# A change to a kernel

A Trainium2 kernel in raw Bass. Each change is traced through the code before it is run; then its result is given, and at the end why.

## The kernel

This version passes the check below. Parts that the changes do not touch are left out, as marked.

~~~python
import math
from contextlib import ExitStack
import concourse.bass as bass
from concourse import mybir
F32 = mybir.dt.float32
BF16 = mybir.dt.bfloat16
I32 = mybir.dt.int32
F32R = mybir.dt.float32r
ALU = mybir.AluOpType
ACT = mybir.ActivationFunctionType
AX = mybir.AxisListType
ds = bass.ds
P = 128
B, T, D = 2, 1024, 512
TOK = B * T
KD = D // P
CH = 512
NCH = TOK // CH
NT = TOK // P
HD = 16
VD = 2 * HD
NH = D // VD
# ... lines 23 to 29 left out
FROWS = SROWS + 2
HALF = P // 2
STACK_LOADS = 2 * (len(Q_PART) + len(K_PART))
KT = T // P
QC = T // CH
QPC = CH // P
HEADS = B * NH
SBUF_ALIGN = 32
GT = 2
GROUPS = FT // GT
# ... lines 40 to 45 stand in the diff
MASKED = -1e30
ZERO_POINT = 128.0
PRING = 4
RING = 4
# ... lines 50 to 53 left out
PART_BUFFERS = 3
# ... lines 55 to 58 left out
        self.name, self.k_dims, self.v_dims, self.causal = name, k_dims, v_dims, causal
# ... lines 60 to 62 left out
        tiles = list(range(self.q_tiles + self.k_tiles))
# ... lines 64 to 76 left out
        later = [x[1] for x in self.items[self.items.index(("shift", 0)):] if x[0] == "unit"]
# ... lines 78 to 118 left out
        for _ in range(HEADS):
# ... lines 120 to 147 left out
L0 = Layer("l0", D, D, False, "VUQWWPRSUWRQVQVVWRQRUUQWUUURRQWQURSQWWXURUVRQWUVRQVQWWRVRQSWWQVSPTTRVSWWWVQR",
           24, (4, 3))
L1 = Layer("l1", D // 4, D // 4, True, "PVRWSQVTQRVUVRWWWUUQRVQWRURWXQRUQUVWRUQVWUVURQRQWTQVRVUWWWQUV",
           20, (3, 2))
class Area:
    def __init__(self, ctx, nc, name, size):
        self.nc, self.name = nc, name
        self.offset = -(-nc.sbuf_base // SBUF_ALIGN) * SBUF_ALIGN
        self.whole = ctx.enter_context(nc.sbuf_tensor(name, [P, size], F32))
    def taken_by(self, user, shape, dtype, at=0):
        return self.nc.alloc_sbuf_tensor_at(f"{self.name}_{user}", shape, dtype, offset=self.offset + 4 * at)
class Split:
    def __init__(self, hi, lo):
        self.hi, self.lo = hi, lo
    def __getitem__(self, at):
        return Split(self.hi[at], self.lo[at])
def product(pe, out, terms, start=True, stop=True):
    passes = [x for lhs, rhs in terms for x in ((lhs.hi, rhs.hi), (lhs.hi, rhs.lo), (lhs.lo, rhs.hi))]
    for i, (lhs, rhs) in enumerate(passes):
        last = pe.matmul(out, lhs, rhs, start=start and i == 0, stop=stop and i == len(passes) - 1)
    return last
# ... lines 169 to 176 stand in the diff
    first_load = xT_d is not None
    attn = attn_area.whole
    with ExitStack() as ctx:
        sb = lambda n, s, d: ctx.enter_context(nc.sbuf_tensor(f"{L.name}_{n}", s, d))
        ps = lambda n, s, d: ctx.enter_context(nc.psum_tensor(f"{L.name}_{n}", s, d))
        sem = lambda n: ctx.enter_context(nc.semaphore(f"{L.name}_{n}"))
# ... lines 183 to 189 stand in the diff
        part = [[sb(f"part{r}{i}", [P, CH], F32R) for i in range(PARTS)] for r in range(PART_BUFFERS)]
        q = [early_q] + [xT.hi[:, 2 * (i % 2):2 * (i % 2) + 2, (i // 2) * T:(i // 2 + 1) * T] for i in range(PAIR_RING)]
# ... lines 192 to 214 left out
        stored = [sem(f"stored{r}") for r in range(PART_BUFFERS)]
# ... lines 216 to 218 left out
        scored, exped, masked, summed, out_copied = (sem("scored"), sem("exped"), sem("masked"), sem("summed"),
                                                     sem("out_copied"))
# ... lines 221 to 227 stand in the diff
            jobs += [(x_stage[:, i, 0:CH], xT[:, i, 0:CH], None) for i in range(KD)]
        qk_jobs = len(jobs)
# ... lines 230 to 319 left out
        def _(pool):
# ... lines 321 to 326 left out
            if first_load:
                for c in range(1, NCH):
                    pool.wait_ge(x_in[c], 16)
                    for i in range(KD):
                        at = (slice(None), i, slice(c * CH, (c + 1) * CH))
# ... lines 332 to 337 stand in the diff
                        off = L.steps[s][2]
                        part = prob[(n * S + s) % PRING][:, :, off:off + P]
# ... lines 340 to 350 stand in the diff
                if L.bank_at[item] >= RING:
                    pe.wait_ge(freed, L.bank_at[item] - RING + 1)
# ... lines 353 to 570 left out
def tile_pipeline(engine, *stages, written_out=WRITTEN_OUT):
    def step(i, par, live=lambda t: True):
        for lag, f in stages:
            if live(i - lag):
                f(i - lag, (par - lag) % 2)
    for i in range(written_out):
        step(i, i % 2, lambda t: t >= 0)
    if written_out < NT:
        with engine.Fori(0, (NT - written_out) // 2, 1) as j:
            for par in range(2):
# ... lines 581 to 642 stand in the diff
                dve.tensor_tensor(normed_T[par].lo[:, :, :], p_nT[:, par, :, :], normed_T[par].hi[:, :, :],
                                  ALU.subtract).then_inc(turned_lo, 1)
            def rest_of_y(t, par):
# ... lines 646 to 725 stand in the diff
        converted = pool.tensor_scalar(piece, piece.bitcast(I32), 1.0, -ZERO_POINT, ALU.mult, ALU.add)
        if done is not None:
            converted.then_inc(done, 1)
def ffn_group_loads(stage, weights, g):
    gate, up, down = weights
# ... lines 731 to 744 stand in the diff
                                               for a in (w[i].hi, w[i].lo)))
        wg, wu, wd = ([cut(i, part, k=k) for i in range(2)] for part, k in ((0, KD), (1, KD), (2, GT)))
# ... lines 747 to 750 left out
        stats = sb("stats", [P, QPC, 6], F32)
        mv = sb("mv", [P, QPC, 2], F32)
        std, rstd, offset = sb("std", [P, QPC], F32), sb("rstd", [P, QPC], F32), sb("offset", [P, QPC], F32)
        group_scales = [sb(f"group_scales{i}", [P, 2, GT], F32) for i in range(2)]
# ... lines 755 to 757 left out
        p_yT = p_d[:, 2:4, :].rearrange("p b (k n) -> p b k n", k=KD)
        loaded, w_in, w_real, w_scaled = sem("loaded"), sem("w_in"), sem("w_real"), sem("w_scaled")
        w_hi, w_lo, scales_ready = sem("w_hi"), sem("w_lo"), sem("scales_ready")
        g_done, u_done, silu_done = sem("g_done"), sem("u_done"), sem("silu_done")
        h_done, h_hi, h_lo = sem("h_done"), sem("h_hi"), sem("h_lo")
        d_done, added, stat1, stat2 = sem("d_done"), sem("added"), sem("stat1"), sem("stat2")
        std_done, rstd_done, offset_done, y_done = sem("std_done"), sem("rstd_done"), sem("offset_done"), sem("y_done")
        y_turned, y_hi, y_lo = sem("y_turned"), sem("y_hi"), sem("y_lo")
        block = ctx.enter_context(nc.Block())
# ... lines 767 to 774 left out
        def _(sp):
            def load(g, par):
                wait_from_first(sp, d_done, (g - 1) * (NCH * QPC))
                for dst, src in ffn_group_loads(stage[par], weights, g):
                    sp.dma_start(dst, src).then_inc(w_in, 16)
            for dst, src in loads:
                sp.dma_start(dst, src).then_inc(loaded, 16)
            load(1, 1)
            with sp.Fori(0, GROUPS // 2 - 1, 1) as j:
                for par in range(2):
                    load(2 * j + 2 + par, par)
            sp.wait_ge(loaded, 16 * len(loads))
            sp.wait_ge(w_in, 16 * 3 * (GROUPS - 1))
        @block.gpsimd
        def _(pool):
            for g in range(1, GROUPS):
                pool.wait_ge(w_in, 16 * 3 * g)
                convert_weights(pool, areas[g % 2], w_real)
        @block.tensor
        def _(pe):
# ... lines 795 to 804 left out
            def down(n, c, par, banks, turned=None):
                pe.wait_ge(h_lo, GT * n + GT)
                for t in range(QPC):
                    if turned is not None:
                        turn(turned * QPC + t)
                    wait_from_first(pe, added, n * QPC + t + 1 - banks)
# ... lines 811 to 813 left out
            def turn(u):
                pe.wait_ge(y_done, u + 1)
                wait_from_first(pe, y_lo, u - 1)
                for i in range(KD):
# ... lines 818 to 824 stand in the diff
                    if not (isinstance(g, int) and n == 0):
                        banks = 2 if isinstance(g, int) and g and c else QPC
                        turned = c - 2 if isinstance(g, int) and g and c >= 2 else None
# ... lines 828 to 833 left out
        def _(act):
            def gate_up(g, c, par):
                n = g * NCH + c
                for i in range(GT):
                    m = n * GT + i
                    act.wait_ge(g_done, m + 1)
                    if c == 0 and i == 0:
                        act.wait_ge(scales_ready, g + 1)
# ... lines 842 to 844 left out
                    act.wait_ge(h_done, m + 1)
# ... lines 846 to 855 stand in the diff
                act.wait_ge(stat2, (c + 1) * QPC)
                wait_from_first(act, rstd_done, c)
                act.activation(std[:, :], mv[:, :, 1], ACT.Sqrt, bias=C.eps[:, 0:1]).then_inc(std_done, 1)
                act.wait_ge(offset_done, c + 1)
                for t in range(QPC):
                    tile = x[:, c * QPC + t, :]
                    act.activation(tile, tile, ACT.Identity, bias=offset[:, t:t + 1], scale=rstd[:, t:t + 1]
                                   ).then_inc(y_done, 1)
            def y_value(c):
                for t in range(QPC):
                    u = c * QPC + t
                    act.wait_ge(y_turned, u + 1)
                    act.activation(xT.hi[:, :, u * P:(u + 1) * P], p_yT[:, t % 2, :, :], ACT.Copy).then_inc(y_hi, 1)
            def group(g, par):
                for c in range(NCH):
# ... lines 871 to 876 left out
                    else:
# ... lines 878 to 885 stand in the diff
            y_value(NCH - 1)
        @block.vector
        def _(dve):
# ... lines 889 to 917 left out
            def add(n, c, final=False, turned=None):
# ... lines 919 to 931 left out
                if final:
# ... lines 933 to 936 left out
                    dve.scalar_tensor_tensor(out=offset[:, :], in0=mv[:, :, 0], scalar=-1.0, in1=rstd[:, :],
                                             op0=ALU.mult, op1=ALU.mult).then_inc(offset_done, 1)
            def prepare(g, par, i):
                if i == 0:
                    wait_from_first(dve, silu_done, (g - 1) * (NCH * GT))
                    wait_from_first(dve, h_done, (g - 1) * (NCH * GT))
                    dve.tensor_copy(group_scales[par][:, :, :], scales[:, :, ds(g * GT, GT)]).then_inc(scales_ready, 1)
                if i == 2:
                    wait_from_first(dve, w_real, 3 * g)
                    for k in range(GT):
                        cols = slice(2 * GW + k * D, 2 * GW + (k + 1) * D)
# ... lines 948 to 954 stand in the diff
                last = isinstance(g, int) and g > 0
                for c in range(NCH):
                    n = g * NCH + c
                    gate_up(g, c, par)
                    if not (isinstance(g, int) and n == 0):
                        add(n - 1, (c - 1) % NCH, last and c > 0, c - 2 if last and c >= 2 else None)
# ... lines 961 to 1051 stand in the diff
    with ExitStack() as ctx:
        sb = lambda n, s, d: ctx.enter_context(nc.sbuf_tensor(f"set_{n}", s, d))
        sem = lambda n: ctx.enter_context(nc.semaphore(f"set_{n}"))
# ... lines 1055 to 1060 left out
        block = ctx.enter_context(nc.Block())
        @block.sync
        def _(sp):
            for dst, src in loads:
                sp.dma_start(dst, src).then_inc(rest_in, 16)
            for l in range(2):
                for e in range(2):
                    for f in range(2):
                        sp.dma_start(vec[:, l, e, f, :], lambdas[l][2 * e + f].partition_broadcast(P)
                                     ).then_inc(v_in, 16)
                for i in range(P // VD):
                    sp.dma_start(norm_w[i * VD:(i + 1) * VD, l:l + 1], norm_ws[l].unsqueeze(1)).then_inc(rest_in, 16)
            sp.wait_ge(rest_in, 16 * (len(loads) + 2 * (P // VD)))
        @block.gpsimd
        def _(pool):
            pool.memset(C.ident[:, :], 0.0).then_inc(blank, 1)
            pool.memset(C.eps[:, :], EPS).then_inc(blank, 1)
            pool.wait_ge(blank, 2)
            pool.affine_select(out=C.ident[:, :], in_=C.ident[:, :], compare_op=ALU.not_equal, fill=1.0, base=0,
                               pattern=[[-1, P]], channel_multiplier=1)
        @block.vector
        def _(dve):
            dve.wait_ge(v_in, 16 * 8)
            dve.tensor_tensor(prod[:, :, :, :], vec[:, :, :, 0, :], vec[:, :, :, 1, :], ALU.mult).then_inc(products, 1)
            dve.wait_ge(products, 1)
            dve.tensor_reduce(dots[:, :, :], prod[:, :, :, :], AX.X, ALU.add).then_inc(products, 1)
            dve.wait_ge(exps, 1)
            for l in range(2):
                dve.scalar_tensor_tensor(out=neg_lambda[l][:, :], in0=lam[:, l, 1:2], scalar=-LAMBDA_INIT,
                                         in1=lam[:, l, 0:1], op0=ALU.add, op1=ALU.subtract)
        @block.scalar
        def _(act):
            act.wait_ge(products, 2)
            act.activation(lam[:, :, :], dots[:, :, :], ACT.Exp).then_inc(exps, 1)
def program(nc, A, out):
    dram = lambda n, s, d: nc.dram_tensor(n, s, d, kind="Internal").ap()
    q_parts = [dram(f"q_parts{l}", (B * D // HD, PARTS * HD, T), F32) for l in range(2)]
    k_parts = [dram(f"k_parts{l}", (B * L.k_dims // HD, PARTS * HD, T), F32) for l, L in enumerate((L0, L1))]
    x0 = A["L0_attn_x"].rearrange("b t d -> (b t) d")
    out = out.rearrange("b t d -> (b t) d")
    with ExitStack() as ctx:
        sb = lambda n, s, d: ctx.enter_context(nc.sbuf_tensor(n, s, d))
        C = Constants()
        C.ident = sb("ident", [P, P], F32)
        C.eps = sb("eps", [P, 1], F32)
# ... lines 1106 to 1111 stand in the diff
        xT_rooms = [Area(ctx, nc, f"xT{i}", KD * TOK) for i in range(2)]
        xT = Split(*(room.taken_by("all", [P, KD, TOK], F32R) for room in xT_rooms))
        attn_area = Area(ctx, nc, "attn", NT * D)
        attn = attn_area.whole
        wo_area = Area(ctx, nc, "wo", KD * D)
        wo_stage = wo_area.whole[:, :].rearrange("p (k n) -> p k n", k=KD)
        by_k = lambda a: a.rearrange("(k p) n -> p k n", p=P)
        qkv0_w = [A[f"L0_attn_{w}_T"] for w in ("wq", "wk", "wv")]
        x_stage = x[:, :].rearrange("p (k n) -> p k n", k=KD)
        setup_phase(
            nc, C, [[A[f"L{l}_attn_lambda_{x}"] for x in ("q1", "k1", "q2", "k2")] for l in range(2)], neg_lambda,
            [A["L0_attn_subln_w"], A["L1_attn_ln_w"]], norm_w,
            [(attn[:, 0:KD * D].rearrange("p (k n) -> p k n", k=KD), by_k(qkv0_w[0])),
# ... lines 1125 to 1165 stand in the diff
         "L0_attn_subln_w", "L0_ffn_down_scale", "L1_attn_lambda_q1",
         "L1_attn_lambda_k1", "L1_attn_lambda_q2", "L1_attn_lambda_k2", "L1_attn_ln_w", "L1_ffn_scale_weight",
# ... lines 1168 to 1180 left out
    A = {name: nc.dram_tensor(f"in_{name}", a.shape, mybir.dt.from_np(a.dtype), kind="ExternalInput").ap()
         for name, a in arrays.items()}
# ... lines 1183 to 1186 left out
~~~

## The check

Each version is built for the chip and then run in the instruction-level simulator with its race detector on. The run must end, and the outputs must be finite and agree with the reference within bounds. A version can fail by a data race, a semaphore race, a deadlock, NaN or inf, wrong values, a read of memory that it has not written, or a refusal by the build. The simulator fills memory that was never written with NaN and refuses most reads of bytes that still belong to an earlier tile.

## Change 1, to the kernel above

~~~diff
--- before.py
+++ after.py
@@ -40,6 +40,9 @@
 GROUP_BUFFERS = 2
 H_SIZE = GROUP_BUFFERS * GT * CH
 WRITTEN_OUT = 6
+LAST_LAG = 6
+HALVINGS = VD.bit_length()
+MIX_WRITTEN_OUT = 8
 GW = KD * GT * P
 EPS = 1e-5
 LAMBDA_INIT = 0.8 - 0.6 * math.exp(-0.3 * 12)
@@ -169,8 +172,8 @@
 def wait_from_first(engine, semaphore, count):
     if not isinstance(count, int) or count > 0:
         engine.wait_ge(semaphore, count)
-def attention_phase(nc, L, xT, q_parts_d, k_parts_d, v_sb, attn_area, w_first, neg_lambda, C, early_q, early_k, loads, w_d=None,
-                    x_stage=None, xT_d=None):
+def attention_phase(nc, L, xT, q_parts_d, k_parts_d, v_sb, attn_area, w_first, neg_lambda, C, early_q, early_k, mean_sq, wo, norm_w,
+                    loads, w_d=None, x_stage=None, xT_d=None):
     S, U, KH, MT = len(L.steps), len(L.pairs), L.k_heads, L.q_tiles + L.k_tiles
     PAIRS = HEADS // 2
     widths = [D, L.k_dims, L.v_dims]
@@ -183,7 +186,7 @@
         w_at = [KD * sum(widths[:i]) for i in range(3)]
         staged = [attn_area.whole[:, w_first + at:w_first + at + KD * x].rearrange("p (k n) -> p k n", k=KD)
                   for at, x in zip(w_at, widths)]
-        w_area = Area(ctx, nc, f"{L.name}_w_hi", max(KD * sum(widths), PRING * 2 * CH + 2 * CH + 2 * QPC * VD))
+        w_area = Area(ctx, nc, f"{L.name}_w_hi", max(KD * sum(widths), PRING * 2 * CH + 2 * CH + 2 * QPC * VD + KT * VD))
         w = [Split(w_area.taken_by(f"w{n}", [P, KD, x], F32R, at),
                    attn_area.taken_by(f"{L.name}_w{n}_lo", [P, KD, x], F32R, w_first + at))
              for n, at, x in zip("qkv", w_at, widths)]
@@ -221,7 +224,9 @@
         filled, freed = sem("filled"), sem("freed")
         shift_made, shift_copied = sem("shift_made"), sem("shift_copied")
         out_recip, out_kept = sem("out_recip"), sem("out_kept")
-        loaded = sem("loaded")
+        loaded, squared, wo_ready = sem("loaded"), sem("squared"), sem("wo_ready")
+        squares = w_area.taken_by("squares", [P, KT, VD], F32, PRING * 2 * CH + 2 * CH + 2 * QPC * VD)
+        wo_stage, wo_split = wo
         block = ctx.enter_context(nc.Block())
         jobs = [(staged[0][:, i, :], w[0][:, i, :], None) for i in range(KD)]
         if first_load:
@@ -332,6 +337,34 @@
                         pool.tensor_copy(xT.hi[at], x_stage[at]).then_inc(pool_hi, 1)
                         pool.wait_ge(pool_hi, (c - 1) * KD + i + 1)
                         pool.tensor_tensor(xT.lo[at], x_stage[at], xT.hi[at], ALU.subtract).then_inc(pool_lo, 1)
+            def square(n):
+                tiles = attn[:, :].rearrange("p (t c) -> p t c", c=D)
+                rows = slice((n // NH) * KT, (n // NH + 1) * KT)
+                head = tiles[:, rows, (n % NH) * VD:(n % NH + 1) * VD]
+                pool.wait_ge(out_kept, QC * (n + 1))
+                if n:
+                    pool.wait_ge(squared, HALVINGS * n)
+                pool.tensor_tensor(squares[:, :, :], head, head, ALU.mult).then_inc(squared, 1)
+                for i in range(1, HALVINGS):
+                    width = VD >> i
+                    to = squares[:, :, 0:width] if width > 1 else mean_sq[:, rows, n % NH:n % NH + 1]
+                    pool.wait_ge(squared, HALVINGS * n + i)
+                    pool.tensor_tensor(to, squares[:, :, 0:width], squares[:, :, width:2 * width], ALU.add
+                                       ).then_inc(squared, 1)
+            def prepare_wo(step):
+                k, what = divmod(step, 3)
+                if step == 0:
+                    pool.wait_ge(loaded, 16 * len(loads))
+                elif step > 0:
+                    pool.wait_ge(wo_ready, step)
+                if what == 0:
+                    op = pool.tensor_scalar(wo_stage[:, k, :], wo_stage[:, k, :], norm_w, 1.0 - LAMBDA_INIT, ALU.mult,
+                                            ALU.mult)
+                elif what == 1:
+                    op = pool.tensor_copy(wo_split.hi[:, k, :], wo_stage[:, k, :])
+                else:
+                    op = pool.tensor_tensor(wo_split.lo[:, k, :], wo_stage[:, k, :], wo_split.hi[:, k, :], ALU.subtract)
+                op.then_inc(wo_ready, 1)
             for n in range(HEADS):
                 for s in range(S):
                     if diagonal(s):
@@ -340,11 +373,15 @@
                         pool.wait_ge(exped, 2 * (n * S + s + 1))
                         pool.affine_select(out=part, in_=part, compare_op=ALU.is_ge, fill=0.0, base=0,
                                            pattern=[[0, 2], [1, P]], channel_multiplier=-1).then_inc(masked, 1)
+                if n:
+                    square(n - 1)
+                if HEADS // 2 < n <= HEADS // 2 + 3 * KD:
+                    prepare_wo(n - HEADS // 2 - 1)
                 if n == 1:
                     pool.wait_ge(summed, 2 * S)
                     for dst, src in loads:
                         pool.dma_start(dst, src).then_inc(loaded, 16)
-            pool.wait_ge(loaded, 16 * len(loads))
+            square(HEADS - 1)
         @block.tensor
         def _(pe):
             def take_bank(item):
@@ -581,62 +618,121 @@
                 step(2 * j + (written_out + par), par)
     for i in range(NT, NT + max(lag for lag, _ in stages)):
         step(i, i % 2, lambda t: t < NT)
-def mix_phase(nc, name, attn, wo_area, norm_w, x, xT, C, loads, convert=None):
+class FirstGroup:
+    def __init__(self, area, hi, d_scale):
+        self.area, self.hi, self.d_scale = area, hi, d_scale
+class LastProduct:
+    def __init__(self, stage, w, scale, bias, out_d):
+        self.stage, self.w, self.scale, self.bias, self.out_d = stage, w, scale, bias, out_d
+def mix_phase(nc, name, attn, mean_sq, wo, x, xT, C, loads, first=None, last=None):
     with ExitStack() as ctx:
         sb = lambda n, s, d: ctx.enter_context(nc.sbuf_tensor(f"{name}_{n}", s, d))
         ps = lambda n, s, d: ctx.enter_context(nc.psum_tensor(f"{name}_{n}", s, d))
         sem = lambda n: ctx.enter_context(nc.semaphore(f"{name}_{n}"))
-        wo_stage = wo_area.whole[:, :].rearrange("p (k n) -> p k n", k=KD)
-        wo = Split(sb("wo_hi", [P, KD, D], F32R), wo_area.taken_by(f"{name}_wo_lo", [P, KD, D], F32R))
-        square = sb("square", [P, D], F32)
-        mean_sq = sb("mean_sq", [P, NH], F32)
-        rms = sb("rms", [P, NH], F32)
-        inv_rms = sb("inv_rms", [P, NH], F32)
+        inv_rms = sb("inv_rms", [P, NT, NH], F32)
         normed = [sb(f"normed{i}", [P, D], F32) for i in range(2)]
         normed_T = [Split(sb(f"normed_T{i}_hi", [P, KD, P], F32R), sb(f"normed_T{i}_lo", [P, KD, P], F32R))
                     for i in range(2)]
-        stats = sb("stats", [P, 6], F32)
-        mv = sb("mv", [P, 2], F32)
+        norms = 2 if last else 1
+        stats = [sb(f"stats{i}", [P, 6], F32) for i in range(norms)]
+        mv = [sb(f"mv{i}", [P, 2], F32) for i in range(norms)]
         idle = sb("idle", [P, 1], F32)
-        std, rstd, offset = sb("std", [P, 1], F32), sb("rstd", [P, 1], F32), sb("offset", [P, 1], F32)
+        std, rstd, offset = ([sb(f"{n}{i}", [P, 1], F32) for i in range(norms)] for n in ("std", "rstd", "offset"))
         p_nT = ps("p_nT", [P, 2, KD, P], F32)
         p_o = ps("p_o", [P, 2, D], F32)
         p_yT = ps("p_yT", [P, 2, KD, P], F32)
-        wo_scaled, wo_hi, wo_lo, loaded = sem("wo_scaled"), sem("wo_hi"), sem("wo_lo"), sem("loaded")
-        squared, summed, rooted, inverted, scaled = (sem("squared"), sem("summed"), sem("rooted"), sem("inverted"),
-                                                     sem("scaled"))
+        p_last = ps("p_last", [P, 2, D], F32)
+        loaded, rooted, inverted, scaled, prepared = (sem("loaded"), sem("rooted"), sem("inverted"), sem("scaled"),
+                                                      sem("prepared"))
         turned, turned_hi, turned_lo, projected = sem("turned"), sem("turned_hi"), sem("turned_lo"), sem("projected")
         added, stat1, stat2, std_done, rstd_done, offset_done, y_done = (
-            sem("added"), sem("stat1"), sem("stat2"), sem("std_done"), sem("rstd_done"), sem("offset_done"),
-            sem("y_done"))
+            [sem(f"{n}{i}") for i in range(norms)]
+            for n in ("added", "stat1", "stat2", "std_done", "rstd_done", "offset_done", "y_done"))
         y_turned, y_hi, y_lo = sem("y_turned"), sem("y_hi"), sem("y_lo")
+        if last:
+            last_done, biased, stored = sem("last_done"), sem("biased"), sem("stored")
         block = ctx.enter_context(nc.Block())
         tile = lambda t: x[:, ds(t, 1), :].squeeze(1)
+        @block.sync
+        def _(sp):
+            for dst, src in loads:
+                sp.dma_start(dst, src).then_inc(loaded, 16)
+            if last:
+                for t in range(NT):
+                    sp.wait_ge(y_done[1], t + 1)
+                    sp.dma_start(last.out_d[t * P:(t + 1) * P, :], x[:, t, :]).then_inc(stored, 16)
+                sp.wait_ge(stored, 16 * NT)
+            sp.wait_ge(loaded, 16 * len(loads))
         @block.gpsimd
         def _(pool):
-            for dst, src in loads:
-                pool.dma_start(dst, src).then_inc(loaded, 16)
-            pool.wait_ge(loaded, 16 * len(loads))
-            if convert is not None:
-                convert_weights(pool, convert)
+            def normalise_heads(t):
+                if t == 0:
+                    pool.wait_ge(inverted, 1)
+                if t >= 2:
+                    pool.wait_ge(turned, t - 1)
+                pool.tensor_tensor(normed[t % 2][:, :].rearrange("p (h w) -> p h w", w=VD),
+                                   attn[:, t * D:(t + 1) * D].rearrange("p (h w) -> p h w", w=VD),
+                                   inv_rms[:, t, :].unsqueeze(2).to_broadcast([P, NH, VD]), ALU.mult
+                                   ).then_inc(scaled, 1)
+            def prepare_first(i):
+                real, hi, lo = first.area.whole, first.hi, first.area.taken_by("first_lo", [P, 3 * GW], F32R)
+                if i == 0:
+                    pool.wait_ge(loaded, 16 * len(loads))
+                if i:
+                    pool.wait_ge(prepared, i)
+                if i < 3:
+                    piece = slice(i * GW, (i + 1) * GW)
+                    op = pool.tensor_scalar(real[:, piece], real[:, piece].bitcast(I32), 1.0, -ZERO_POINT, ALU.mult,
+                                            ALU.add)
+                elif i < 3 + GT:
+                    piece = slice(2 * GW + (i - 3) * D, 2 * GW + (i - 2) * D)
+                    op = pool.tensor_tensor(real[:, piece], real[:, piece], first.d_scale, ALU.mult)
+                elif i < 6 + GT:
+                    piece = slice((i - 3 - GT) * GW, (i - 2 - GT) * GW)
+                    op = pool.tensor_copy(hi[:, piece], real[:, piece])
+                else:
+                    piece = slice((i - 6 - GT) * CH, (i - 5 - GT) * CH)
+                    op = pool.tensor_tensor(lo[:, piece], real[:, piece], hi[:, piece], ALU.subtract)
+                op.then_inc(prepared, 1)
+            def prepare_last(i):
+                what, k = divmod(i, KD)
+                if i == 0:
+                    pool.wait_ge(loaded, 16 * len(loads))
+                if i:
+                    pool.wait_ge(prepared, i)
+                if what == 0:
+                    op = pool.tensor_tensor(last.stage[:, k, :], last.stage[:, k, :], last.scale, ALU.mult)
+                elif what == 1:
+                    op = pool.tensor_copy(last.w.hi[:, k, :], last.stage[:, k, :])
+                else:
+                    op = pool.tensor_tensor(last.w.lo[:, k, :], last.stage[:, k, :], last.w.hi[:, k, :], ALU.subtract)
+                op.then_inc(prepared, 1)
+            def add_bias(t):
+                pool.wait_ge(y_turned, t + 1)
+                pool.tensor_tensor(x[:, t, :], x[:, t, :], last.bias, ALU.add).then_inc(biased, 1)
+            pieces = (6 + GT + 3 * GW // CH) if first else 0
+            for t in range(NT + LAST_LAG):
+                if t < NT:
+                    normalise_heads(t)
+                if first and 2 <= t < NT:
+                    for i in range((t - 2) * pieces // (NT - 2), (t - 1) * pieces // (NT - 2)):
+                        prepare_first(i)
+                if last and 1 <= t <= LAST_LAG - 1:
+                    for i in range((t - 1) * 3 * KD // (LAST_LAG - 1), t * 3 * KD // (LAST_LAG - 1)):
+                        prepare_last(i)
+                if last and 0 <= t - LAST_LAG + 1 < NT:
+                    add_bias(t - LAST_LAG + 1)
         @block.vector
         def _(dve):
-            def invert(t, par):
-                dve.wait_ge(rooted, t + 1)
-                wait_from_first(dve, scaled, t)
-                dve.reciprocal(inv_rms[:, :], rms[:, :]).then_inc(inverted, 1)
-                dve.wait_ge(inverted, t + 1)
-                wait_from_first(dve, turned, t - 1)
-                dve.tensor_tensor(normed[par][:, :].rearrange("p (h w) -> p h w", w=VD),
-                                  attn[:, ds(t * D, D)].rearrange("p (h w) -> p h w", w=VD),
-                                  inv_rms[:, :].unsqueeze(2).to_broadcast([P, NH, VD]), ALU.mult).then_inc(scaled, 1)
-            def scalars(t, par):
-                dve.wait_ge(std_done, t + 1)
-                wait_from_first(dve, y_done, t)
-                dve.reciprocal(rstd[:, :], std[:, :]).then_inc(rstd_done, 1)
-                dve.wait_ge(rstd_done, t + 1)
-                dve.scalar_tensor_tensor(out=offset[:, :], in0=mv[:, 0:1], scalar=-1.0, in1=rstd[:, :],
-                                         op0=ALU.mult, op1=ALU.mult).then_inc(offset_done, 1)
+            def scalars(l):
+                def of(t, par):
+                    dve.wait_ge(std_done[l], t + 1)
+                    wait_from_first(dve, y_done[l], t)
+                    dve.reciprocal(rstd[l][:, :], std[l][:, :]).then_inc(rstd_done[l], 1)
+                    dve.wait_ge(rstd_done[l], t + 1)
+                    dve.scalar_tensor_tensor(out=offset[l][:, :], in0=mv[l][:, 0:1], scalar=-1.0, in1=rstd[l][:, :],
+                                             op0=ALU.mult, op1=ALU.mult).then_inc(offset_done[l], 1)
+                return of
             def rest_of_turned(t, par):
                 dve.wait_ge(turned_hi, t + 1)
                 wait_from_first(dve, projected, t - 1)
@@ -646,80 +742,82 @@
                 dve.wait_ge(y_hi, t + 1)
                 dve.tensor_tensor(xT.lo[:, :, ds(t * P, P)], p_yT[:, par, :, :], xT.hi[:, :, ds(t * P, P)],
                                   ALU.subtract).then_inc(y_lo, 1)
-            def mean_squares(t, par):
-                dve.wait_ge(squared, t + 1)
-                wait_from_first(dve, rooted, t)
-                dve.tensor_reduce(mean_sq[:, :], square[:, :].rearrange("p (h w) -> p h w", w=VD), AX.X,
-                                  ALU.add).then_inc(summed, 1)
-            def add(t, par):
-                dve.wait_ge(projected, t + 1)
-                dve.tensor_tensor(tile(t), p_o[:, par, :], tile(t), ALU.add).then_inc(added, 1)
-                dve.wait_ge(added, t + 1)
-                dve.memset(idle[:, :], 0.0)
-                dve.bn_stats(stats[:, :], tile(t)).then_inc(stat1, 1)
-                dve.wait_ge(stat1, t + 1)
-                wait_from_first(dve, offset_done, t)
-                dve.memset(idle[:, :], 0.0)
-                dve.bn_aggr(mv[:, :], stats[:, :]).then_inc(stat2, 1)
-            for k in range(KD):
-                dve.tensor_scalar(wo_stage[:, k, :], wo_stage[:, k, :], norm_w, 1.0 - LAMBDA_INIT, ALU.mult,
-                                  ALU.mult).then_inc(wo_scaled, 1)
-            for k in range(KD):
-                dve.wait_ge(wo_hi, k + 1)
-                dve.tensor_tensor(wo.lo[:, k, :], wo_stage[:, k, :], wo.hi[:, k, :], ALU.subtract).then_inc(wo_lo, 1)
-            tile_pipeline(dve, (1, invert), (4, scalars), (2, rest_of_turned), (6, rest_of_y), (0, mean_squares),
-                          (3, add))
+            def add(l):
+                def of(t, par):
+                    if l:
+                        dve.wait_ge(last_done, t + 1)
+                        dve.wait_ge(biased, t + 1)
+                    else:
+                        dve.wait_ge(projected, t + 1)
+                    p_sum = p_last if l else p_o
+                    dve.tensor_tensor(tile(t), p_sum[:, par, :], tile(t), ALU.add).then_inc(added[l], 1)
+                    dve.wait_ge(added[l], t + 1)
+                    dve.memset(idle[:, :], 0.0)
+                    dve.bn_stats(stats[l][:, :], tile(t)).then_inc(stat1[l], 1)
+                    dve.wait_ge(stat1[l], t + 1)
+                    wait_from_first(dve, offset_done[l], t)
+                    dve.memset(idle[:, :], 0.0)
+                    dve.bn_aggr(mv[l][:, :], stats[l][:, :]).then_inc(stat2[l], 1)
+                return of
+            dve.wait_ge(rooted, 1)
+            dve.reciprocal(inv_rms[:, :, :], inv_rms[:, :, :]).then_inc(inverted, 1)
+            later = ((LAST_LAG + 1, scalars(1)), (LAST_LAG, add(1))) if last else ()
+            tile_pipeline(dve, (3, scalars(0)), (1, rest_of_turned), (5, rest_of_y), (2, add(0)), *later,
+                          written_out=MIX_WRITTEN_OUT)
         @block.scalar
         def _(act):
-            def root(t, par):
-                act.wait_ge(summed, t + 1)
-                wait_from_first(act, inverted, t)
-                act.activation(rms[:, :], mean_sq[:, :], ACT.Sqrt, bias=C.eps[:, 0:1], scale=1.0 / VD
-                               ).then_inc(rooted, 1)
-            def deviation(t, par):
-                act.wait_ge(stat2, t + 1)
-                wait_from_first(act, rstd_done, t)
-                act.activation(std[:, :], mv[:, 1:2], ACT.Sqrt, bias=C.eps[:, 0:1]).then_inc(std_done, 1)
+            def deviation(l):
+                def of(t, par):
+                    act.wait_ge(stat2[l], t + 1)
+                    wait_from_first(act, rstd_done[l], t)
+                    act.activation(std[l][:, :], mv[l][:, 1:2], ACT.Sqrt, bias=C.eps[:, 0:1]).then_inc(std_done[l], 1)
+                return of
             def turned_value(t, par):
                 act.wait_ge(turned, t + 1)
                 wait_from_first(act, projected, t - 1)
                 act.activation(normed_T[par].hi[:, :, :], p_nT[:, par, :, :], ACT.Copy).then_inc(turned_hi, 1)
-            def squares(t, par):
-                wait_from_first(act, summed, t)
-                act.activation(square[:, :], attn[:, ds(t * D, D)], ACT.Square).then_inc(squared, 1)
-            def normalise(t, par):
-                act.wait_ge(offset_done, t + 1)
-                act.activation(tile(t), tile(t), ACT.Identity, bias=offset[:, 0:1], scale=rstd[:, 0:1]
-                               ).then_inc(y_done, 1)
+            def normalise(l):
+                def of(t, par):
+                    act.wait_ge(offset_done[l], t + 1)
+                    act.activation(tile(t), tile(t), ACT.Identity, bias=offset[l][:, 0:1], scale=rstd[l][:, 0:1]
+                                   ).then_inc(y_done[l], 1)
+                return of
             def y_value(t, par):
                 act.wait_ge(y_turned, t + 1)
                 act.activation(xT.hi[:, :, ds(t * P, P)], p_yT[:, par, :, :], ACT.Copy).then_inc(y_hi, 1)
-            for k in range(KD):
-                act.wait_ge(wo_scaled, k + 1)
-                act.activation(wo.hi[:, k, :], wo_stage[:, k, :], ACT.Copy).then_inc(wo_hi, 1)
-            tile_pipeline(act, (1, root), (4, deviation), (2, turned_value), (6, y_value), (0, squares),
-                          (4, normalise))
+            act.activation(inv_rms[:, :, :], mean_sq[:, :, :], ACT.Sqrt, bias=C.eps[:, 0:1], scale=1.0 / VD
+                           ).then_inc(rooted, 1)
+            later = ((LAST_LAG + 1, deviation(1)), (LAST_LAG + 1, normalise(1))) if last else ()
+            tile_pipeline(act, (3, deviation(0)), (1, turned_value), (5, y_value), (3, normalise(0)), *later,
+                          written_out=MIX_WRITTEN_OUT)
         @block.tensor
         def _(pe):
             def turn(t, par):
                 pe.wait_ge(scaled, t + 1)
                 wait_from_first(pe, turned_lo, t - 1)
                 for i in range(KD):
-                    last = pe.transpose(p_nT[:, par, i, :], normed[par][:, i * P:(i + 1) * P], C.ident[:, :])
-                last.then_inc(turned, 1)
+                    turning = pe.transpose(p_nT[:, par, i, :], normed[par][:, i * P:(i + 1) * P], C.ident[:, :])
+                turning.then_inc(turned, 1)
             def project(t, par):
                 pe.wait_ge(turned_lo, t + 1)
-                wait_from_first(pe, added, t - 1)
+                wait_from_first(pe, added[0], t - 1)
                 product(pe, p_o[:, par, :], [(normed_T[par][:, i, :], wo[:, i, :]) for i in range(KD)]
                         ).then_inc(projected, 1)
             def turn_y(t, par):
-                pe.wait_ge(y_done, t + 1)
+                pe.wait_ge(y_done[0], t + 1)
                 wait_from_first(pe, y_lo, t - 1)
                 for i in range(KD):
-                    last = pe.transpose(p_yT[:, par, i, :], x[:, t, i * P:(i + 1) * P], C.ident[:, :])
-                last.then_inc(y_turned, 1)
-            pe.wait_ge(wo_lo, KD)
-            tile_pipeline(pe, (3, project), (5, turn_y), (1, turn), written_out=NT)
+                    turning = pe.transpose(p_yT[:, par, i, :], x[:, t, i * P:(i + 1) * P], C.ident[:, :])
+                turning.then_inc(y_turned, 1)
+            def project_last(t, par):
+                if t == 0:
+                    pe.wait_ge(prepared, 3 * KD)
+                pe.wait_ge(y_lo, t + 1)
+                wait_from_first(pe, added[1], t - 1)
+                product(pe, p_last[:, par, :], [(xT[:, i, t * P:(t + 1) * P], last.w[:, i, :]) for i in range(KD)]
+                        ).then_inc(last_done, 1)
+            later = ((LAST_LAG, project_last),) if last else ()
+            tile_pipeline(pe, (2, project), (4, turn_y), (0, turn), *later, written_out=NT)
 def convert_weights(pool, area, done=None):
     for i in range(3):
         piece = area.whole[:, i * GW:(i + 1) * GW]
@@ -731,14 +829,14 @@
     cut = lambda i, **sizes: stage[:, i * GW:(i + 1) * GW].rearrange("p (k n) -> p k n", **sizes)
     return [(cut(0, k=KD), gate[:, :, ds(g * (GT * P), GT * P)]), (cut(1, k=KD), up[:, :, ds(g * (GT * P), GT * P)]),
             (cut(2, k=GT), down[:, ds(g * GT, GT), :])]
-def ffn_phase(nc, weights, areas, d_scale, room, scales, x, xT, C, loads):
+def ffn_phase(nc, weights, areas, first_hi, d_scale, room, scales, x, xT, C, loads):
     name = "ffn"
     with ExitStack() as ctx:
         sb = lambda n, s, d: ctx.enter_context(nc.sbuf_tensor(f"{name}_{n}", s, d))
         ps = lambda n, s, d: ctx.enter_context(nc.psum_tensor(f"{name}_{n}", s, d))
         sem = lambda n: ctx.enter_context(nc.semaphore(f"{name}_{n}"))
-        w = [Split(sb(f"w{i}_hi", [P, 3 * GW], F32R), area.taken_by("lo", [P, 3 * GW], F32R))
-             for i, area in enumerate(areas)]
+        w = [Split(hi, area.taken_by("lo", [P, 3 * GW], F32R))
+             for hi, area in zip((first_hi, sb("w1_hi", [P, 3 * GW], F32R)), areas)]
         stage = [area.whole[:, :].bitcast(I32) for area in areas]
         real = [area.whole[:, :] for area in areas]
         cut = lambda i, part, **sizes: Split(*(a[:, part * GW:(part + 1) * GW].rearrange("p (k n) -> p k n", **sizes)
@@ -818,7 +916,7 @@
                     last = pe.transpose(p_yT[:, u % 2, i, :], x[:, u, i * P:(i + 1) * P], C.ident[:, :])
                 last.then_inc(y_turned, 1)
             def group(g, par):
-                pe.wait_ge(w_lo, 3 * g + 3)
+                wait_from_first(pe, w_lo, 3 * g)
                 for c in range(NCH):
                     n = g * NCH + c
                     gate_up(n, c, par)
@@ -846,10 +944,9 @@
                     wait_from_first(act, d_done, (n - 1) * QPC)
                     act.activation(h.hi[:, c % 2, i, :], h_full[i % 2][:, :], ACT.Copy).then_inc(h_hi, 1)
             def prepare(g, par, i):
-                if not isinstance(g, int) or g:
-                    act.wait_ge(w_real, 3 * g + i - 2)
+                act.wait_ge(w_real, 3 * g + i - 2)
                 if i == 2:
-                    act.wait_ge(w_scaled, GT * g + GT)
+                    act.wait_ge(w_scaled, GT * g)
                 piece = slice(i * GW, (i + 1) * GW)
                 act.activation(w[par].hi[:, piece], real[par][:, piece], ACT.Copy).then_inc(w_hi, 1)
             def deviation(c):
@@ -878,8 +975,6 @@
                         for i in PREPARED[c]:
                             wait_from_first(act, d_done, g * NCH * QPC)
                             prepare(g + 1, 1 - par, i)
-            for i in range(3):
-                prepare(0, 0, i)
             over_groups(act, group)
             y_value(NCH - 2)
             deviation(NCH - 1)
@@ -948,7 +1043,7 @@
                         dve.tensor_tensor(real[par][:, cols], real[par][:, cols], d_scale[:, :], ALU.mult
                                           ).then_inc(w_scaled, 1)
                 piece = slice(i * GW, (i + 1) * GW)
-                dve.wait_ge(w_hi, 3 * g + i + 1)
+                dve.wait_ge(w_hi, 3 * g + i - 2)
                 dve.tensor_tensor(w[par].lo[:, piece], real[par][:, piece], w[par].hi[:, piece], ALU.subtract
                                   ).then_inc(w_lo, 1)
             def group(g, par):
@@ -961,91 +1056,11 @@
                     if not last:
                         for i in PREPARED[c]:
                             prepare(g + 1, 1 - par, i)
-            for i in range(3):
-                prepare(0, 0, i)
+            dve.tensor_copy(group_scales[0][:, :, :], scales[:, :, 0:GT]).then_inc(scales_ready, 1)
             over_groups(dve, group)
             add(GROUPS * NCH - 1, NCH - 1, True, NCH - 2)
             for t in range(QPC):
                 rest_of_y((NCH - 1) * QPC + t)
-def linear_phase(nc, w_area, scale, bias, x, xT, out_d, C):
-    name = "lin"
-    BANKS = 4
-    with ExitStack() as ctx:
-        sb = lambda n, s, d: ctx.enter_context(nc.sbuf_tensor(f"{name}_{n}", s, d))
-        ps = lambda n, s, d: ctx.enter_context(nc.psum_tensor(f"{name}_{n}", s, d))
-        sem = lambda n: ctx.enter_context(nc.semaphore(f"{name}_{n}"))
-        w_stage = w_area.whole[:, :].rearrange("p (k n) -> p k n", k=KD)
-        w = Split(sb("w_hi", [P, KD, D], F32R), w_area.taken_by("lin_w_lo", [P, KD, D], F32R))
-        stats = sb("stats", [P, 6], F32)
-        mv = sb("mv", [P, 2], F32)
-        idle = sb("idle", [P, 1], F32)
-        std, rstd, offset = sb("std", [P, 1], F32), sb("rstd", [P, 1], F32), sb("offset", [P, 1], F32)
-        p_o = ps("p_o", [P, 2, D], F32)
-        w_scaled, w_hi, w_lo = sem("w_scaled"), sem("w_hi"), sem("w_lo")
-        o_done, biased, added, stat1, stat2, std_done, rstd_done, offset_done, y_done = (
-            sem("o_done"), sem("biased"), sem("added"), sem("stat1"), sem("stat2"), sem("std_done"),
-            sem("rstd_done"), sem("offset_done"), sem("y_done"))
-        stored = sem("stored")
-        block = ctx.enter_context(nc.Block())
-        tile = lambda t: x[:, ds(t, 1), :].squeeze(1)
-        @block.sync
-        def _(sp):
-            for t in range(NT):
-                sp.wait_ge(y_done, t + 1)
-                sp.dma_start(out_d[t * P:(t + 1) * P, :], x[:, t, :]).then_inc(stored, 16)
-            sp.wait_ge(stored, 16 * NT)
-        @block.gpsimd
-        def _(pool):
-            with pool.Fori(0, NT, 1) as t:
-                pool.tensor_tensor(tile(t), tile(t), bias, ALU.add).then_inc(biased, 1)
-        @block.tensor
-        def _(pe):
-            def project(t, par):
-                wait_from_first(pe, added, t - 1)
-                product(pe, p_o[:, par, :], [(xT[:, i, t * P:(t + 1) * P], w[:, i, :]) for i in range(KD)]
-                        ).then_inc(o_done, 1)
-            pe.wait_ge(w_lo, KD)
-            tile_pipeline(pe, (0, project), written_out=NT)
-        @block.scalar
-        def _(act):
-            def deviation(t, par):
-                act.wait_ge(stat2, t + 1)
-                wait_from_first(act, rstd_done, t)
-                act.activation(std[:, :], mv[:, 1:2], ACT.Sqrt, bias=C.eps[:, 0:1]).then_inc(std_done, 1)
-            def normalise(t, par):
-                act.wait_ge(offset_done, t + 1)
-                act.activation(tile(t), tile(t), ACT.Identity, bias=offset[:, 0:1], scale=rstd[:, 0:1]
-                               ).then_inc(y_done, 1)
-            for k in range(KD):
-                act.wait_ge(w_scaled, k + 1)
-                act.activation(w.hi[:, k, :], w_stage[:, k, :], ACT.Copy).then_inc(w_hi, 1)
-            tile_pipeline(act, (1, deviation), (1, normalise))
-        @block.vector
-        def _(dve):
-            def add(t, par):
-                dve.wait_ge(o_done, t + 1)
-                dve.wait_ge(biased, t + 1)
-                dve.tensor_tensor(tile(t), p_o[:, par, :], tile(t), ALU.add).then_inc(added, 1)
-                dve.wait_ge(added, t + 1)
-                dve.memset(idle[:, :], 0.0)
-                dve.bn_stats(stats[:, :], tile(t)).then_inc(stat1, 1)
-                dve.wait_ge(stat1, t + 1)
-                wait_from_first(dve, offset_done, t)
-                dve.memset(idle[:, :], 0.0)
-                dve.bn_aggr(mv[:, :], stats[:, :]).then_inc(stat2, 1)
-            def scalars(t, par):
-                dve.wait_ge(std_done, t + 1)
-                wait_from_first(dve, y_done, t)
-                dve.reciprocal(rstd[:, :], std[:, :]).then_inc(rstd_done, 1)
-                dve.wait_ge(rstd_done, t + 1)
-                dve.scalar_tensor_tensor(out=offset[:, :], in0=mv[:, 0:1], scalar=-1.0, in1=rstd[:, :],
-                                         op0=ALU.mult, op1=ALU.mult).then_inc(offset_done, 1)
-            for k in range(KD):
-                dve.tensor_tensor(w_stage[:, k, :], w_stage[:, k, :], scale, ALU.mult).then_inc(w_scaled, 1)
-            for k in range(KD):
-                dve.wait_ge(w_hi, k + 1)
-                dve.tensor_tensor(w.lo[:, k, :], w_stage[:, k, :], w.hi[:, k, :], ALU.subtract).then_inc(w_lo, 1)
-            tile_pipeline(dve, (1, scalars), (0, add))
 class Constants:
     pass
 def setup_phase(nc, C, lambdas, neg_lambda, norm_ws, norm_w, loads):
@@ -1106,6 +1121,7 @@
         neg_lambda = [sb(f"neg_lambda{l}", [P, 1], F32) for l in range(2)]
         norm_w = sb("norm_w", [P, 2], F32)
         scales = sb("scales", [P, 2, FT], F32)
+        mean_sq = sb("mean_sq", [P, NT, NH], F32)
         x_area = Area(ctx, nc, "x", NT * D)
         x = x_area.whole
         x_tiles = x[:, :].rearrange("p (t c) -> p t c", c=D)
@@ -1125,41 +1141,53 @@
              (x_stage[:, :, 0:CH], by_k(A["x_T"])[:, :, 0:CH]),
              (scales[:, 0, :], A["L0_ffn_gate_scale_T"]), (scales[:, 1, :], A["L0_ffn_up_scale_T"])])
         with ExitStack() as layer:
-            v_sb = layer.enter_context(nc.sbuf_tensor("v_all0", [P, NT * L0.v_dims], F32))
-            attention_phase(nc, L0, xT, q_parts[0], k_parts[0], v_sb, attn_area, 0, neg_lambda[0][:, 0:1], C,
+            v_area = Area(layer, nc, "v_all0", NT * L0.v_dims)
+            wo = (wo_stage, Split(v_area.taken_by("wo_hi", [P, KD, D], F32R), wo_area.taken_by("wo_lo0", [P, KD, D], F32R)))
+            attention_phase(nc, L0, xT, q_parts[0], k_parts[0], v_area.whole, attn_area, 0, neg_lambda[0][:, 0:1], C,
                             x_area.taken_by("early_q", [P, 2, TOK], F32R)[:, :, 0:T],
-                            x_area.taken_by("early_k", [P, 2, TOK], F32R, 2 * TOK)[:, :, 0:T],
+                            x_area.taken_by("early_k", [P, 2, TOK], F32R, 2 * TOK)[:, :, 0:T], mean_sq, wo,
+                            norm_w[:, 0:1],
                             [(x_tiles, x0.rearrange("(t p) d -> p t d", p=P)), (wo_stage, by_k(A["L0_attn_wo_T"]))],
                             qkv0_w, x_stage, A["x_T"])
         with ExitStack() as layer:
+            wo_room = Area(layer, nc, "wo_room", KD * D)
+            assert wo_room.offset == v_area.offset
             ffn_areas = [Area(layer, nc, f"ffn_w{i}", 3 * GW) for i in range(2)]
+            first_hi = layer.enter_context(nc.sbuf_tensor("first_hi", [P, 3 * GW], F32R))
             d_scale = layer.enter_context(nc.sbuf_tensor("d_scale", [P, D], F32))
             w_gud = [by_k(A[f"L0_ffn_{w}_w_T"]) for w in ("gate", "up", "down")]
             loads = [(d_scale[:, :], A["L0_ffn_down_scale"].partition_broadcast(P))]
-            mix_phase(nc, "mix0", attn, wo_area, norm_w[:, 0:1], x_tiles, xT, C,
-                      loads + ffn_group_loads(ffn_areas[0].whole[:, :].bitcast(I32), w_gud, 0), ffn_areas[0])
+            mix_phase(nc, "mix0", attn, mean_sq, wo[1], x_tiles, xT, C,
+                      loads + ffn_group_loads(ffn_areas[0].whole[:, :].bitcast(I32), w_gud, 0),
+                      FirstGroup(ffn_areas[0], first_hi, d_scale[:, :]))
             qkv1_loads, w_at = [], 2 * H_SIZE
             for w in ("Wq", "Wk", "Wv"):
                 src = by_k(A[f"L1_attn_{w}_T"])
                 width = KD * src.shape[2]
                 qkv1_loads.append((attn[:, w_at:w_at + width].rearrange("p (k n) -> p k n", k=KD), src))
                 w_at += width
-            ffn_phase(nc, w_gud, ffn_areas, d_scale, attn_area, scales, x_tiles, xT, C, qkv1_loads)
+            ffn_phase(nc, w_gud, ffn_areas, first_hi, d_scale, attn_area, scales, x_tiles, xT, C, qkv1_loads)
         with ExitStack() as layer:
+            wo1_hi = layer.enter_context(nc.sbuf_tensor("wo1_hi", [P, KD, D], F32R))
             v_sb = layer.enter_context(nc.sbuf_tensor("v_all1", [P, NT * L1.v_dims], F32))
             early = ExitStack()
             early_q = early.enter_context(nc.sbuf_tensor("early_q", [P, 2, T], F32R))
             early_k = early.enter_context(nc.sbuf_tensor("early_k", [P, 1, T], F32R))
+            wo = (wo_stage, Split(wo1_hi, wo_area.taken_by("wo_lo1", [P, KD, D], F32R)))
             attention_phase(nc, L1, xT, q_parts[1], k_parts[1], v_sb, attn_area, 2 * H_SIZE, neg_lambda[1][:, 0:1], C,
-                            early_q[:, :, :], early_k[:, :, :], [(wo_stage, by_k(A["L1_attn_Wo_T"]))])
+                            early_q[:, :, :], early_k[:, :, :], mean_sq, wo, norm_w[:, 1:2],
+                            [(wo_stage, by_k(A["L1_attn_Wo_T"]))])
             early.close()
             lin_area = Area(layer, nc, "lin_w", KD * D)
+            lin_stage = lin_area.whole[:, :].rearrange("p (k n) -> p k n", k=KD)
+            lin_w = Split(layer.enter_context(nc.sbuf_tensor("lin_w_hi", [P, KD, D], F32R)),
+                          lin_area.taken_by("lin_w_lo", [P, KD, D], F32R))
             lin_rows = layer.enter_context(nc.sbuf_tensor("lin_rows", [P, 2, D], F32))
-            mix_phase(nc, "mix1", attn, wo_area, norm_w[:, 1:2], x_tiles, xT, C,
-                      [(lin_area.whole[:, :].rearrange("p (k n) -> p k n", k=KD), by_k(A["L1_ffn_weight_T"])),
+            mix_phase(nc, "mix1", attn, mean_sq, wo[1], x_tiles, xT, C,
+                      [(lin_stage, by_k(A["L1_ffn_weight_T"])),
                        (lin_rows[:, 0, :], A["L1_ffn_scale_weight"].partition_broadcast(P)),
-                       (lin_rows[:, 1, :], A["L1_ffn_bias"].partition_broadcast(P))])
-            linear_phase(nc, lin_area, lin_rows[:, 0, :], lin_rows[:, 1, :], x_tiles, xT, out, C)
+                       (lin_rows[:, 1, :], A["L1_ffn_bias"].partition_broadcast(P))],
+                      last=LastProduct(lin_stage, lin_w, lin_rows[:, 0, :], lin_rows[:, 1, :], out))
 TRANSPOSED = ["L0_attn_wq", "L0_attn_wk", "L0_attn_wv", "L0_attn_wo", "L0_ffn_gate_w", "L0_ffn_up_w",
               "L0_ffn_down_w", "L1_attn_Wq", "L1_attn_Wk", "L1_attn_Wv", "L1_attn_Wo", "L1_ffn_weight"]
 PLAIN = ["L0_attn_x", "L0_attn_lambda_q1", "L0_attn_lambda_k1", "L0_attn_lambda_q2", "L0_attn_lambda_k2",
~~~

### Trace

1. Hunks in order.
   - Constants `LAST_LAG = 6`, `HALVINGS`, `MIX_WRITTEN_OUT = 8`.
   - `attention_phase` takes `mean_sq`, `wo`, `norm_w`; the second bound in `w_area`'s max grows by `KT * VD`; new semaphores `squared`, `wo_ready`; new view `squares`.
   - The Pool stream gains `square` and `prepare_wo`; its closing `loaded` wait goes.
   - `mix_phase` is rewritten: `inv_rms [P, NT, NH]`, per-norm `stats/mv/std/rstd/offset`, `p_last`, loads on SP, Pool normalises heads and prepares weights, optional last product.
   - `ffn_phase` takes `first_hi`; group 0 preparation is removed and counts shift by one group.
   - `linear_phase` is deleted. `program` adds `mean_sq`, `v_area`, `wo_room`, `first_hi`, `wo1_hi`, `lin_w`.

2. `squares` placement. The offset is 4096 + 1024 + 256 = 5376 floats, the size 8*32 = 256, the end 5632. L0's area is max(6144, 5632) = 6144. L1's is max(3072, 5632) = 5632. Both fit. In L0 it overlaps the `w` v piece (4096..6144). Would weights still be read? The out buffers at 4096..5376 already overlap that piece, and `square(0)` starts only after head 0's output. Lifetimes are consistent with the regions in use.

3. `square(n)` counts. VD = 32, so HALVINGS = 6: one multiply and i = 1..5 with widths 16, 8, 4, 2, 1. Increments per head are 6. For n = 0 the halving waits are 1..5; for n = 1 the first wait is 6, then 7..11; for n = 31 the first wait is 186. Every read follows a wait on the previous Pool write. At i = 5 the target is `mean_sq[:, rows, n % NH:n % NH + 1]`, shape [P, 8, 1], matching. All 16*16 entries are written over 32 heads.

4. Source of the squares: `pool.wait_ge(out_kept, QC * (n + 1))`. Is `out_kept` the completion of the write into `attn`, twice per head? The lines that increment it are left out. The printed lines give neither contradiction nor proof. Can Pool stall the others? Masks of head n precede `square(n - 1)`, which needs only head n-1's output, whose masks came before. No cycle appears.

5. `prepare_wo`. HEADS = 32, so n = 17..28 gives steps 0..11, exactly 3*KD. Step 0 waits on `loaded`; step s waits `wo_ready >= s`. The loads were issued at n = 1, so the removed closing wait is covered. In L0 `hi` is the first 2048 floats of `v_all0`. Is v still needed there? By then `square(16)` has waited out_kept 34, so all of batch 0 is finished. With v stored by token tile the 2048 floats are tiles 0..3 of batch 0; the store lines are left out, but the [P, NT * v_dims] shape fits that. `lo` sits exactly over `wo_stage`, elementwise in place.

6. Lifetime of `wo_hi` beyond L0's stack. `wo_room` is the first allocation of the next layer stack, as `v_area` was of the previous, with the same base, so the assertion holds and nothing else takes 8 KiB there. `wo1_hi` comes before `v_all1` and stays to the end of the layer.

7. Space. Permanent: x 32768, xT 65536, attn 32768, wo 8192, ident 512, mean_sq 1024, small ones about 256: 141056 B. FFN adds 8192 + 24576 + 12288 + 2048 + 12288 = 59392, giving 200448 against about 212,800. About 12,350 B are left for `stats`, small scalars and the buffers in left-out lines 747-750; two pairs of [P, CH] would need 8192. Mix0: 141056 + 47104 + about 13.1 KiB is below the limit. L0 attention grows only by `mean_sq`; its total cannot be formed. PSUM in mix is 2+2+2+2 = 8 banks, exactly all.

8. Mix front. ACT writes `inv_rms` (rooted 1), DVE inverts it (inverted 1), Pool waits at t = 0. `normed[t % 2]` at t = 2 waits turned 1, so turn(0) has read it. `turn(t)` waits `turned_lo >= t-1`, so bank t%2 has been read by both ACT and DVE. DVE reads a bank after `turned_hi`, so ACT and DVE never share it at once. No Pool operand is in PSUM.

9. Pipelines. Largest lag is 7 and 8 steps are written out, so the loop begins at i = 8 with t = 1, par (0-7)%2 = 1, correct. Loop trips are (16-8)/2 = 4; the tail covers i = 16..22.
   Cycle test at step i: PE `project_last(i-6)` needs y_lo from DVE step i-1; DVE `add(1)(i-6)` needs it and `biased`, from Pool iteration i-1, which needs `turn_y(i-6)`, PE step i-2. ACT `deviation(1)(i-7)` needs DVE step i-1; `scalars(1)(i-7)` needs that ACT value; `normalise(1)` follows. Pool `normalise_heads(i)` needs turn(i-2). All arrows point backwards.

10. Norm buffers. `bn_stats(t)` overwrites `stats` read by `bn_aggr(t-1)`: `scalars(t-1)` stands between on DVE and waits std_done t, which follows stat2. For l = 1 the order 7, then 6, gives the same. `mv` is guarded by `offset_done`, `offset` by `y_done`. Separate lists per norm prevent mixing.

11. Last product. `prepare_last` over t = 1..5 runs 0..1, 2..3, 4..6, 7..8, 9..11: 12 increments, equal to `3 * KD`. `add_bias` starts at t = 5 and ends with 15 at t = 20; the range reaches 21. It waits `y_turned`, hence after PE read x[t] and ACT wrote it. DVE waits both `last_done` and `biased`. SP stores after `y_done[1]`. `p_last` reuse waits `added[1] >= t-1`.

12. First FFN group. pieces = 6 + 2 + 6 = 14, one for each t = 2..15. 0..2 convert, 3..4 scale columns 2048..3071, 5..7 copy to hi, 8..13 subtract 512 columns each, to 3072. Serial waits on `prepared` order all. `taken_by("first_lo", ...)` runs 14 times with one name. Does the builder accept a repeated name? No page states either; it stays a risk, not a finding.

13. Loads now on SP. The Trainium skill's DMA page says a cast needs SWDGE. The FFN's own SP stream already moves the same int32 group loads; scale and bias rows and the linear weight go to F32, with no zero point applied after. The lines that build the arrays are left out; nothing points to a cast.

14. FFN counts. For g = 1: w_real 3g+i-2 = 1..3, w_scaled 2, w_hi 1..3, PE w_lo 3; producers now start at group 1, so all match. Group 0 needs none, since mix ended. `scales_ready`: the initial copy gives 1, `prepare(1)` gives 2, ACT waits g+1. DVE's scaled use of `group_scales[0]` follows an ACT result that waited on it.

15. Forecast. The riskiest new access is `square` reading `attn` behind `out_kept`; the closing line is `pool.wait_ge(out_kept, QC * (n + 1))`, with its producer unseen. The repeated `first_lo` name is the second risk. Counts, lifetimes, banks and pipeline order all close, so a pass is expected.

Verdict before the run: it passes the check (chance of passing: 77 in 100).

### Result

The version read memory that it had not written, or went out of bounds.

~~~text
RuntimeError: Attempt to read data for sbuf tensor ffn_w0_lo_16337 (id: 89) accessed memory that's potentially conflicting with
  - ffn_w0_first_lo_15493 (line 161, 
~~~

## Trying a fix

The message refuses a read through `ffn_w0_lo_16337` (id 89), because its bytes may belong to `ffn_w0_first_lo_15493`; the text is cut after "line 161,". Both lie at offset 0 of `ffn_areas[0]`. The change writes group 0's low half in `mix_phase`, through a `first_lo` that `prepare_first` makes anew on each of 14 calls, six of which write 512 columns. `ffn_phase` then makes another tensor, `lo`, and group 0's matmuls read it although nothing has written through it. Before the change `lo` was written and read in one phase. The repair must supply one tensor for all six writes and the reads. Making it in `program` and passing it beside the high half, as a `Split` under the name `first_hi`, does that; merely caching `first_lo` would leave the second tensor. `wo` and `lin_w` already share theirs.

~~~diff
--- before.py
+++ after.py
@@ -676,5 +676,5 @@
                                    ).then_inc(scaled, 1)
             def prepare_first(i):
-                real, hi, lo = first.area.whole, first.hi, first.area.taken_by("first_lo", [P, 3 * GW], F32R)
+                real, hi, lo = first.area.whole, first.hi.hi, first.hi.lo
                 if i == 0:
                     pool.wait_ge(loaded, 16 * len(loads))
@@ -836,6 +836,5 @@
         ps = lambda n, s, d: ctx.enter_context(nc.psum_tensor(f"{name}_{n}", s, d))
         sem = lambda n: ctx.enter_context(nc.semaphore(f"{name}_{n}"))
-        w = [Split(hi, area.taken_by("lo", [P, 3 * GW], F32R))
-             for hi, area in zip((first_hi, sb("w1_hi", [P, 3 * GW], F32R)), areas)]
+        w = [first_hi, Split(sb("w1_hi", [P, 3 * GW], F32R), areas[1].taken_by("lo", [P, 3 * GW], F32R))]
         stage = [area.whole[:, :].bitcast(I32) for area in areas]
         real = [area.whole[:, :] for area in areas]
@@ -1154,5 +1153,6 @@
             assert wo_room.offset == v_area.offset
             ffn_areas = [Area(layer, nc, f"ffn_w{i}", 3 * GW) for i in range(2)]
-            first_hi = layer.enter_context(nc.sbuf_tensor("first_hi", [P, 3 * GW], F32R))
+            first_hi = Split(layer.enter_context(nc.sbuf_tensor("first_hi", [P, 3 * GW], F32R)),
+                             ffn_areas[0].taken_by("lo", [P, 3 * GW], F32R))
             d_scale = layer.enter_context(nc.sbuf_tensor("d_scale", [P, D], F32))
             w_gud = [by_k(A[f"L0_ffn_{w}_w_T"]) for w in ("gate", "up", "down")]
~~~

Group 0's low half is now written and read through one tensor, so the refused read has a writer of its own. The view occupies the existing area: no space is added, and no wait or count changes. An early view over a staging area already works for `wo_lo0`. The remaining risk is a second fault in the later groups, the second attention layer or `mix1`, which the stopped run may not have reached; their printed counts close. Chance of passing: 85 in 100.

The patched version passed the check.

The pass confirms that one `lo` tensor, made in `program`, satisfies the check through both phases; the version was not run on a chip. Address, shape, instructions and waits stay the same, so the patch settles ownership in the checker and a chip would do as before. No overlap and no part of the change is given up. The name `first_hi` now holds both halves. The printed lines show no other such pair.

## Why change 1 failed

The rule that decides the case is that, for most reads, bytes must be read under the tensor that wrote them; it comes from the check and its message. Before the change, `for i in range(3): prepare(0, 0, i)` kept write and read inside `ffn_phase`.

By the code, both views start at `self.offset` with `at=0` and have the same shape and dtype, and the phases follow one another. A chip would therefore read exactly the written bytes; the failing version was not run on one.

The trace in hindsight. Step 14 stopped short at "Group 0 needs none, since mix ended." That holds for semaphore counts and time order, but the step never asked under which tensor `w[0].lo` had been written. Step 15 then wrote "Counts, lifetimes, banks and pipeline order all close, so a pass is expected", and ranked the read of `attn` behind `out_kept` as the main risk, which is not what the message reports. Step 12 had the other half in hand, `taken_by("first_lo", ...)`, and asked only whether the repeated name would be accepted. The build did not refuse it.

Step 6 followed the lifetime of `wo_hi`, whose handle travels in `wo[1]`, but did not ask the same writer-and-reader question of the FFN pair. There the hi half travels too, while the lo half is rebuilt by `area.taken_by("lo", ...)`. With the stated rule on an earlier tile's bytes, that asymmetry and the deleted `prepare(0, 0, i)` loops showed the failure before the run. The byte totals and the pipeline lags in steps 7, 9 and 11 recount correctly, except that the 256 B for the small tensors in step 7 is an estimate: it includes `scales`, whose `FT` is set in a left-out line.

To carry over. When preparation of a buffer moves into an earlier phase, check that the later phase reads through the very tensor object that was written. This checker refuses most reads through a second `taken_by` view while the bytes still belong to the first, even when the offset and the order are right.
